# A change to a kernel

A Trainium2 kernel in raw Bass. Each change is traced through the code before it is run; then its result is given, and at the end why.

## The inputs

From the reference program:

~~~python
kernel_name = 'mk_adj_resnorm_d2_adj_r2_b4ab22'
_drawn_inputs = setup_inputs
def setup_inputs(seed: int=0):
    np.random.seed(seed)
    _w = jnp.asarray
    def _rec_inputs():
        import jax
        import jax.numpy as jnp
        _gk = jax.random.key(seed)
        x = -0.0002928 + 1 * jax.random.normal(jax.random.fold_in(_gk, 1), (8, 1024, 128), jnp.float32)
        _w = (1.0 + jnp.arange(1024, dtype=jnp.float32)) ** (-0.5)
        _w = _w / _w.mean()
        _pij = jnp.clip(0.00390625 * _w[:, None] * _w[None, :], 0.0, 1.0)
        _a = jax.random.uniform(jax.random.fold_in(_gk, 2), (1024, 1024)) < _pij
        adj = _a.astype(jnp.int32)
        return (x, adj)
    x, adj = _rec_inputs()
    def _L0_gnn_setup():
        import jax, jax.numpy as jnp
        import numpy as np
        NEG_BIG = -9000000000000000.0
        key = jax.random.key(seed)
        k1, k2, k3, k4 = jax.random.split(key, 4)
        bs, N, Fin, Fout = (8, 1024, 128, 128)
        x = jax.random.normal(k1, (bs, N, Fin), dtype=jnp.float32)
        adj = jax.random.randint(k2, (N, N), 0, 2, dtype=jnp.int32)
        W = jax.random.normal(k3, (Fin, Fout), dtype=jnp.float32) * (1.414 / np.sqrt(Fin))
        a = jax.random.normal(k4, (2 * Fout, 1), dtype=jnp.float32) * 0.1
        return {'x': x, 'adj': adj, 'W': W, 'a': a}
    _L0_gnn_all = _L0_gnn_setup()
    _L0_gnn_in = {k: v for k, v in _L0_gnn_all.items() if k in ('W', 'a')}
    del _L0_gnn_all
    def _L1_gnn_setup():
        import jax, jax.numpy as jnp
        import numpy as np
        ALPHA = 0.2
        EPS = 1e-06
        key = jax.random.key(seed)
        ks = jax.random.split(key, 8)
        B, N, D, H = (2, 1024, 128, 8)
        dh = D // H
        x = jax.random.normal(ks[0], (B, N, D), dtype=jnp.float32)
        adj = jax.random.randint(ks[1], (N, N), 0, 2, dtype=jnp.int32)
        adj = jnp.maximum(adj, jnp.eye(N, dtype=jnp.int32))
        p = jax.random.uniform(ks[2], (B, N, N), dtype=jnp.float32)
        prior = p / jnp.sum(p, axis=-1, keepdims=True)
        W = jax.random.normal(ks[3], (H, D, dh), dtype=jnp.float32) * (1.0 / np.sqrt(D))
        a_src = jax.random.normal(ks[4], (H, dh), dtype=jnp.float32) * (1.0 / np.sqrt(dh))
        a_dst = jax.random.normal(ks[5], (H, dh), dtype=jnp.float32) * (1.0 / np.sqrt(dh))
        beta_tilde = jnp.ones((), dtype=jnp.float32)
        W_out = jax.random.normal(ks[6], (D, D), dtype=jnp.float32) * (1.0 / np.sqrt(D))
        return {'x': x, 'adj': adj, 'prior': prior, 'W': W, 'a_src': a_src, 'a_dst': a_dst, 'beta_tilde': beta_tilde, 'W_out': W_out}
    _L1_gnn_all = _L1_gnn_setup()
    _L1_gnn_in = {k: v for k, v in _L1_gnn_all.items() if k in ('W', 'a_src', 'a_dst', 'beta_tilde', 'W_out')}
    del _L1_gnn_all
    return {'x': x, 'adj': adj, 'L0_gnn_W': _L0_gnn_in['W'], 'L0_gnn_a': _L0_gnn_in['a'], 'L1_gnn_W': _L1_gnn_in['W'], 'L1_gnn_a_src': _L1_gnn_in['a_src'], 'L1_gnn_a_dst': _L1_gnn_in['a_dst'], 'L1_gnn_beta_tilde': _L1_gnn_in['beta_tilde'], 'L1_gnn_W_out': _L1_gnn_in['W_out']}
def setup_inputs(seed=0):
    import zlib
    import numpy as np
    out = dict(_drawn_inputs(seed))
    spreads = {}
    factors = {}
    for name, (base, spread) in spreads.items():
        noise = np.random.default_rng([zlib.crc32(name.encode()), seed]).standard_normal(out[name].shape)
        drawn = base * np.exp(spread * noise) if base else spread * noise
        out[name] = jnp.asarray(drawn.astype(out[name].dtype))
    for name, factor in factors.items():
        out[name] = (out[name] * factor).astype(out[name].dtype)
    return out
~~~

## The kernel

This version passes the check below. Parts that the changes do not touch are left out, as marked.

~~~python
import concourse.bass as bass
from concourse import mybir
from contextlib import ExitStack
F32 = mybir.dt.float32
BF16 = mybir.dt.bfloat16
U8 = mybir.dt.uint8
FP8 = mybir.dt.float8e4
I32 = mybir.dt.int32
ALU = mybir.AluOpType
ACT = mybir.ActivationFunctionType
AX = mybir.AxisListType
RMAX = bass.bass_isa.ReduceOp.max
P = 128
BS, N, D, H = 8, 1024, 128, 8
NT = N // P
DH = D // H
NH = BS * H
KW = DH + 1
VW = 2 * KW
SLOPE = 0.2
LN_EPS = 1e-5
LOG_EPS = 1e-6
STEEP = 2.0 ** 60
EDGE_SHIFT = 5
EDGE_BYTE = 1 << EDGE_SHIFT
EDGE = 0.125
AC = (5, 6)
ACT_X1T, ACT_PROJ = 3, 5
DVE_PROJ = 6
PE_X1T = 5
class Links:
    def __init__(self, eng, sem, per):
        self.eng, self.sem, self.per = eng, sem, per
    def begin(self, b):
        self.b, self.k = b, 0
    def link(self, ins):
        self.k += 1
        ins.then_inc(self.sem, 1)
        self.eng.wait_ge(self.sem, self.b * self.per + self.k)
    def end(self):
        assert self.k == self.per, (self.k, self.per)
def gnn_kernel(nc, x, adj, w0, a0, w1, a_src, a_dst, beta, w_out, out):
    ctx = ExitStack()
    with ctx:
        def sb(name, shape, dt=F32, where=ctx):
            return where.enter_context(nc.sbuf_tensor(name, shape, dt))
        def sem(name):
            return ctx.enter_context(nc.semaphore(name))
        x1_dram = nc.dram_tensor("x1_scratch", (BS, N, D), F32, kind="Internal").ap()
        es_dram = nc.dram_tensor("es_scratch", (NH, N), F32, kind="Internal").ap()
# ... lines 51 to 65 left out
        BD = sb("BD", [P, NT, NH, 2])
# ... lines 67 to 77 left out
        mv = sb("mv", [P, NT, 2])
        rstd = sb("rstd", [P, NT])
        rstd_e = sb("rstd_e", [P, NT])
        lneps = sb("lneps", [P, NT])
        mhalf = sb("mhalf", [P, NT])
        rden = sb("rden", [P, NT * H])
        rslope = sb("rslope", [P, 1])
        idle = sb("idle", [P, 1])
# ... lines 86 to 91 left out
        x1b = sb("x1b", [P, NT, D], F32, L0)
# ... lines 93 to 95 left out
        hp = sb("hp", [P, NT, D], F32, L0)
# ... lines 97 to 104 left out
        adj_in = [Pt[1][:, s, :].bitcast(I32) for s in range(4)]
        Gi = [Pt[1][:, 4, s * 512:(s + 1) * 512].bitcast(BF16) for s in range(2)]
# ... lines 107 to 115 left out
        C = [sb(f"C{q}", [P, NT, N], U8) for q in range(2)]
        srow = [sb(f"srow{q}", [P, N]) for q in range(4)]
        Hm = [sb(f"Hm{q}", [P, NT, N], FP8) for q in range(2)]
        V = [sb(f"V{q}", [P, NT, VW, 3]) for q in range(4)]
# ... lines 120 to 124 left out
        yout = sb("yout", [P, NT, D])
        XT = ctx.enter_context(nc.psum_tensor("XT", [P, 1024], F32))
        HH = ctx.enter_context(nc.psum_tensor("HH", [P, 3, 512], F32))
        OUT = ctx.enter_context(nc.psum_tensor("OUT", [P, 3, 512], F32))
# ... lines 129 to 131 left out
        TP = XT
        OPb = [HH[:, 2, :], OUT[:, 2, :]]
        def third(t, w):
            return [(t[:, 0:2, 0:3 * w].rearrange("p k (t w) -> p k t w", w=w), 0, 6),
                    (t[:, 2, 0:2 * w].rearrange("p (t w) -> p t w", w=w), 6, 8)]
        adj_ld = [sem(f"adj_ld{s}") for s in range(4)]
        w_ld, const_ok = sem("w_ld"), sem("const_ok")
        gi_ok, gT_ps, gt_ok, gtn_ok = sem("gi_ok"), sem("gT_ps"), sem("gt_ok"), sem("gtn_ok")
# ... lines 140 to 143 left out
        xr0_ld = [sem(f"xr0_ld{q}") for q in range(2)]
        xT_ps, xT_ok, h_ps, s1_ps = sem("xT_ps"), sem("xT_ok"), sem("h_ps"), sem("s1_ps")
        h_ok, mx_ok, gmx_ok, s2_ok, bd_lnk, R_ok = [sem(n) for n in
            ("h_ok", "mx_ok", "gmx_ok", "s2_ok", "bd_lnk", "R_ok")]
        relu_ok, P_ok, out_ps, out_rd, min_ok, elu_ok = [sem(n) for n in
            ("relu_ok", "P_ok", "out_ps", "out_rd", "min_ok", "elu_ok")]
        mv_ok, x1_ok, x1_st, x1T_ps, x1T_ok = [sem(n) for n in
            ("mv_ok", "x1_ok", "x1_st", "x1T_ps", "x1T_ok")]
        xp_ps, xp_ok, ed_ok, es_ps, es_ok, es_st = [sem(n) for n in
            ("xp_ps", "xp_ok", "ed_ok", "es_ps", "es_ok", "es_st")]
        f_lnk, m_lnk, n_lnk, p_lnk, pf_lnk, pm_lnk = [sem(n) for n in
            ("f_lnk", "m_lnk", "n_lnk", "p_lnk", "pf_lnk", "pm_lnk")]
        pad_ok, cmp_ok = sem("pad_ok"), sem("cmp_ok")
# ... lines 157 to 161 left out
        hc_ok, hT_ps, hT_ok, op_ps, op_rd, y_ok, y_st, xres_ld = [sem(n) for n in
            ("hc_ok", "hT_ps", "hT_ok", "op_ps", "op_rd", "y_ok", "y_st", "xres_ld")]
        k_lnk, t_lnk, mv1_ok, pt_lnk = [sem(n) for n in ("k_lnk", "t_lnk", "mv1_ok", "pt_lnk")]
        x_t = x.rearrange("b (t p) d -> b p t d", p=P)
        x1_t = x1_dram.rearrange("b (t p) d -> b p t d", p=P)
        out_t = out.rearrange("b (t p) d -> b p t d", p=P)
        adj_t = adj.rearrange("(t p) j -> t p j", p=P)
        N_W = 8
        def l0_steps(eng, body):
            body(0, 0, 0)
            with eng.Fori(0, (BS - 2) // 2) as t:
                body(t * 2 + 1, 1, t)
                body(t * 2 + 2, 0, t + 1)
            body(BS - 1, 1, BS // 2 - 1)
        def is_first(b):
            return isinstance(b, int) and b == 0
        def is_last(b):
            return isinstance(b, int) and b == BS - 1
        block = ctx.enter_context(nc.Block())
        @block.sync
        def _(sp):
            sp.dma_start(wraw, w0).then_inc(w_ld, 16)
            sp.dma_start(W1[:, 0:D].rearrange("d (h f) -> d h f", h=H),
                         w1.rearrange("h d f -> d h f")).then_inc(w_ld, 16)
            for k in range(2):
                sp.dma_start(a1c[:, k:k + 1], a0[k * P:(k + 1) * P, :]).then_inc(w_ld, 16)
            sp.dma_start(asb, a_src.rearrange("h f -> (h f)").partition_broadcast(P)).then_inc(w_ld, 16)
            sp.dma_start(adb, a_dst.rearrange("h f -> (h f)").partition_broadcast(P)).then_inc(w_ld, 16)
            sp.dma_start(woraw, w_out).then_inc(w_ld, 16)
            sp.dma_start(lp[:], beta.partition_broadcast(P)).then_inc(w_ld, 16)
            sp.dma_start(xin[0][:], x_t[0]).then_inc(xin_ld[0], 16)
            for t in range(NT):
                if t >= 4:
                    sp.wait_ge(gi_ok, t - 3)
                sp.dma_start(adj_in[t % 4], adj_t[t]).then_inc(adj_ld[t % 4], 16)
            sp.dma_start(xin[1][:], x_t[1]).then_inc(xin_ld[1], 16)
            for q in range(2):
                sp.dma_start(xres0[q][:], x_t[q]).then_inc(xr0_ld[q], 16)
            def load_in(b, q):
                sp.wait_ge(xT_ps, b + 1)
                sp.dma_start(xin[q][:], x_t[bass.ds(b + 2, 1)].rearrange("o p t d -> (o p) t d")
                             if not isinstance(b, int) else x_t[b + 2]).then_inc(xin_ld[q], 16)
            def load_res(b, q):
                sp.dma_start(xres0[q][:], x_t[bass.ds(b + 2, 1)].rearrange("o p t d -> (o p) t d")
                             if not isinstance(b, int) else x_t[b + 2]).then_inc(xr0_ld[q], 16)
            def store_es(b):
                sp.wait_ge(es_ok, b + 1)
                sp.dma_start(es_dram[bass.ds(b * H, H), :], es_row[:]).then_inc(es_st, 16)
            def store_x1(b):
                sp.wait_ge(x1_ok, b + 1)
                sp.dma_start(x1_t[bass.ds(b, 1)].rearrange("o p t d -> (o p) t d")
                             if not isinstance(b, int) else x1_t[b], x1b[:]).then_inc(x1_st, 16)
            load_in(0, 0)
            with sp.Fori(0, 2) as t:
                for b, q in ((t * 2 + 1, 1), (t * 2 + 2, 0)):
                    load_in(b, q)
                    store_x1(b - 1)
                    load_res(b - 1, 1 - q)
                    store_es(b - 1)
            load_in(5, 1)
            store_x1(4)
            load_res(4, 0)
            store_es(4)
            store_x1(5)
            load_res(5, 1)
            store_es(5)
            store_x1(6)
            sp.wait_ge(es_st, 16)
            sp.wait_ge(cmp_ok, 1)
            sp.wait_ge(out_ps, BS - 1)
            def load_row(b, h):
                n = b * H + h
                if not (isinstance(b, int) and n < 4):
                    sp.wait_ge(ccmp_a, n - 3)
                    sp.wait_ge(ccmp_v, n - 3)
                sp.dma_start(srow[h % 4][:], es_dram[bass.ds(n, 1), :].rearrange("o n -> (o n)")
                             .partition_broadcast(P)).then_inc(srow_ld[h % 4], 16)
# ... lines 239 to 245 left out
            for h in range(4, H):
                load_row(0, h)
            sp.wait_ge(es_st, 16 * BS)
            with sp.Fori(1, BS) as b:
                for h in range(H):
                    load_row(b, h)
        @block.gpsimd
        def _(pool):
# ... lines 254 to 265 left out
                pool.memset(crow0[q][:], 0.0).then_inc(set_lnk, 1)
            pool.wait_ge(set_lnk, 4)
            for q in range(2):
                pool.memset(crow0[q][0:1, 0, D:D + 1], float(N))
                pool.memset(hA[q][:, :, D:D + 1], 1.0)
            pool.memset(emptyb[:], 0.0).then_inc(pad_ok, 1)
            def edges(t):
                pool.wait_ge(adj_ld[t % 4], 16 * (t // 4 + 1))
                if t >= 2:
                    pool.wait_ge(gT_ps, t - 1)
                pool.tensor_scalar(Gi[t % 2], adj_in[t % 4], 0.0, EDGE, ALU.is_gt, ALU.mult).then_inc(gi_ok, 1)
            pf = Links(pool, pf_lnk, 1)
            pm = Links(pool, pm_lnk, 2)
            def front(b):
                pf.begin(b)
                pool.wait_ge(mx_ok, b + 1)
                if not is_first(b):
                    pool.wait_ge(R_ok, b)
                pool.tensor_tensor(idle[:], lneps[:, 0:1], lneps[:, 0:1], ALU.add)
                pf.link(pool.partition_all_reduce(smax[:, 1:2], smax[:, 0:1], P, RMAX))
                pool.tensor_tensor(smax[:, 2:3], smax[:, 1:2], rslope[:], ALU.mult).then_inc(gmx_ok, 1)
                pf.end()
            def normalise(links, b, ready, y, dst, done):
                links.begin(b)
                pool.wait_ge(ready, b + 1)
                links.link(pool.tensor_tensor(rstd_e[:], mv[:, :, 1], lneps[:], ALU.add))
                links.link(pool.tensor_tensor(rstd[:], rstd_e[:], mhalf[:], ALU.pow))
                pool.tensor_tensor(idle[:], lneps[:, 0:1], lneps[:, 0:1], ALU.add)
                for t in range(NT):
                    last = pool.tensor_scalar(dst[:, t, :], y[:, t, :], mv[:, t, 0:1], rstd[:, t:t + 1],
                                              ALU.subtract, ALU.mult)
                last.then_inc(done, 1)
                links.end()
            def normalise0(b):
                if not is_first(b):
                    pool.wait_ge(x1_st, b * 16)
                    pool.wait_ge(x1T_ps, b)
                normalise(pm, b, mv_ok, hp, x1b, x1_ok)
            for t in range(NT):
                if t == 2:
                    front(0)
                edges(t)
            pool.memset(csum3[:], 0.0).then_inc(set_lnk, 1)
            pool.wait_ge(set_lnk, 5)
            pool.memset(csum3[0:1, :, VW - 1, 0], float(N)).then_inc(pad_ok, 1)
            def step(b, q, _):
                if not is_last(b):
                    front(b + 1)
                if not is_first(b):
                    normalise0(b - 1)
            l0_steps(pool, step)
            normalise0(BS - 1)
            pool.wait_ge(ed_mx, 1)
            pool.partition_all_reduce(M64[:], m64[:], P, RMAX).then_inc(ed_gmx, 1)
            pool.wait_ge(head_ok, 1)
            vl = Links(pool, v_lnk, 2)
            def values(b, h):
                n = b * H + h
# ... lines 324 to 333 left out
                vl.link(pool.tensor_copy(vk[:, :, :, DH:KW].rearrange("p t k o -> p t (k o)"), bdn))
                hi = v[:].bitcast(BF16).rearrange("p t f (k u) -> p (t f) k u", u=2)[:, :, :, 1]
                w = v[:].rearrange("p t f k -> p (t f) k")
                vl.link(pool.tensor_tensor(w[:, :, 1], w[:, :, 0], hi[:, :, 0], ALU.subtract))
                pool.tensor_tensor(w[:, :, 2], w[:, :, 1], hi[:, :, 1], ALU.subtract).then_inc(V_ok, 1)
                vl.end()
            pt = Links(pool, pt_lnk, 2)
            def l1_batch(b):
                for h in range(H):
                    values(b, h)
                    if h == 5 and not is_first(b):
                        normalise(pt, b - 1, mv1_ok, yout, yout, y_ok)
            l1_batch(0)
            with pool.Fori(1, BS) as b:
                l1_batch(b)
            normalise(pt, BS - 1, mv1_ok, yout, yout, y_ok)
        @block.scalar
        def _(act):
            a = nc.scalar
            act.wait_ge(w_ld, 16 * N_W)
            act.wait_ge(const_ok, 1)
            def chain(ins, k):
                ins.then_inc(lp_lnk, 1)
                act.wait_ge(lp_lnk, k)
# ... lines 358 to 362 left out
            def negate_mask(t0, t1):
                a.activation(GtN[:, t0:t1, :], Gt[:, t0:t1, :], ACT.Copy, scale=-1.0, saturate=False)\
                 .then_inc(gtn_ok, 1)
            bdl = Links(act, bd_lnk, 3)
            def front(b, q):
                act.wait_ge(xT_ps, b + 1)
                a.activation(xT[:], XT[:], ACT.Copy, accum_out=csx[q][:]).then_inc(xT_ok, 1)
                act.wait_ge(mx_ok, b + 1)
                for v, t0, t1 in third(HH, D + 1):
                    last = a.activation(hA[q][:, t0:t1, 0:D] if t0 else
                                        hA[q][:, t0:t1, 0:D].rearrange("p (k t) d -> p k t d", k=2),
                                        v[..., 0:D], ACT.Copy)
                last.then_inc(h_ok, 1)
                act.wait_ge(s2_ok, b + 1)
                bdl.begin(b)
                bdl.link(a.activation(bd[q][:, 0:NT], s2p[:], ACT.Exp))
                bdl.link(a.activation(bd[q][:, NT:2 * NT], s2p[:], ACT.Exp, scale=SLOPE))
                bdl.link(a.activation(bd[q][:, 2 * NT:], bd[q][:, NT:2 * NT], ACT.Copy, scale=-1.0))
                bdl.end()
                act.wait_ge(s1_ps, b + 1)
                act.wait_ge(gmx_ok, b + 1)
                a.activation(Rb[:], XT[:], ACT.Exp, scale=1.0 - SLOPE, bias=smax[:, 2:3]).then_inc(R_ok, 1)
            def scores(b, q, between):
                act.wait_ge(R_ok, b + 1)
                if not (isinstance(b, int) and b < 2):
                    act.wait_ge(out_ps, b - 1)
                for c in range(NT):
                    a.activation(Pt[q][:, c, :], Rb[:], ACT.Relu, scale=bd[q][:, c:c + 1],
                                 bias=bd[q][:, 2 * NT + c:2 * NT + c + 1]).then_inc(relu_ok, 1)
                    if between and c in between:
                        between[c]()
            def copy_x1T(b):
                act.wait_ge(x1T_ps, b + 1)
                a.activation(x1T[:], XT[:], ACT.Copy, accum_out=csx1[:]).then_inc(x1T_ok, 1)
            def copy_proj(b):
                act.wait_ge(ed_ok, b + 1)
                for v, t0, t1 in third(HH, D + 2 * H):
                    o = xp[:, t0:t1, bass.ds(b * D, D)]
                    last = a.activation(o if t0 else o.rearrange("p (k t) d -> p k t d", k=2),
                                        v[..., 0:D], ACT.Copy)
                last.then_inc(xp_ok, 1)
                act.wait_ge(es_ps, b + 1)
                if not is_first(b):
                    act.wait_ge(es_st, b * 16)
                a.activation(es_row[:], XT[0:H, :], ACT.Copy).then_inc(es_ok, 1)
            def elu(b):
                act.wait_ge(min_ok, b + 1)
                a.activation(et[:], et[:], ACT.Exp).then_inc(elu_ok, 1)
            def step(b, q, _):
                if not is_last(b):
                    front(b + 1, 1 - q)
                if not is_first(b):
                    elu(b - 1)
                if is_last(b):
                    copy_x1T(b - 1)
                    copy_proj(b - 1)
                else:
                    scores(b + 1, 1 - q, None if is_first(b) else
                           {ACT_X1T: lambda: copy_x1T(b - 1), ACT_PROJ: lambda: copy_proj(b - 1)})
            front(0, 0)
            scores(0, 0, None)
            act.wait_ge(gt_ok, NT)
            act.wait_ge(w_ok, 1)
            act.wait_ge(gT_ps, NT)
            l0_steps(act, step)
            def compare(b, h):
                n = b * H + h
                act.wait_ge(srow_ld[h % 4], (b * 2 + h // 4 + 1) * 32)
                if not (isinstance(b, int) and n < 2):
                    act.wait_ge(hm_ok, n - 1)
                for c in range(AC[h % 2]):
                    last = a.activation(C[h % 2][:, c, :], srow[h % 4][:], ACT.Sigmoid, scale=STEEP,
                                        bias=cmph[h % 4][:, 0, c:c + 1])
                last.then_inc(ccmp_a, 1)
            for k in range(2):
                compare(0, k)
                negate_mask(k * 4, k * 4 + 4)
            elu(BS - 1)
            copy_x1T(BS - 1)
            copy_proj(BS - 1)
            act.wait_ge(edp_ok, 1)
            a.activation(BD[:, :, :, 0], edp[:], ACT.Exp, bias=lp[:])
            a.activation(Dexp[:], edp[:], ACT.Exp, scale=SLOPE, bias=lp[:])
            a.activation(R1[:], esm[:], ACT.Exp, scale=1.0 - SLOPE).then_inc(bexp_ok, 1)
# ... lines 447 to 449 left out
            def store_y(b):
                act.wait_ge(y_ok, b + 1)
                act.dma_start(out_t[b] if isinstance(b, int) else
                              out_t[bass.ds(b, 1)].rearrange("o p t d -> (o p) t d"), yout[:]).then_inc(y_st, 16)
            def load_res(b):
                act.dma_start(xres[:], x1_t[b] if isinstance(b, int) else
                              x1_t[bass.ds(b, 1)].rearrange("o p t d -> (o p) t d")).then_inc(xres_ld, 16)
            def l1_batch(b):
                for h in range(2 if is_first(b) else 0, H):
                    compare(b, h)
                    if h == 3 and not is_first(b):
                        copy_hT(b - 1)
                if is_first(b):
                    act.wait_ge(x1_st, 16 * BS)
                else:
                    store_y(b - 1)
                load_res(b)
# ... lines 467 to 473 left out
        def _(dve):
# ... lines 475 to 489 left out
            dve.wait_ge(lp_lnk, 5)
            v.tensor_tensor(tiny[:, 6:7], tiny[:, 2:3], tiny[:, 3:4], ALU.add).then_inc(z_lnk, 1)
            dve.wait_ge(z_lnk, 3)
            v.tensor_tensor(lp[:], tiny[:, 6:7], tiny[:, 5:6], ALU.mult).then_inc(w_ok, 1)
            def mask_copy(t):
                dve.wait_ge(gT_ps, t + 1)
                v.tensor_copy(Gt[:, :, t * P:(t + 1) * P],
                              OUT[:, t % 2, :].bitcast(BF16).rearrange("p (c i) -> p c i", c=NT), saturate=False).then_inc(gt_ok, 1)
            def mask_all():
                for t in range(NT):
                    mask_copy(t)
                dve.wait_ge(deg_ps, 1)
                dve.wait_ge(pad_ok, 1)
                v.tensor_scalar(emptyb[0:1, :], XT[0:1, :], 0.0, EDGE, ALU.is_equal, ALU.mult).then_inc(empty_ok, 1)
            def three_parts(links, src, rest, hi, mid, lo):
                links.link(v.tensor_copy(hi, src))
                links.link(v.tensor_tensor(rest, src, hi, ALU.subtract))
# ... lines 507 to 511 left out
            nl = Links(dve, n_lnk, 3)
            def front(b, q):
                fl.begin(b)
                dve.wait_ge(h_ps, b + 1)
                if not is_first(b):
                    dve.wait_ge(gmx_ok, b)
                for hv, t0, t1 in third(HH, D + 1):
                    s = s2c[:, t0:t1]
                    last = v.tensor_copy(s if t0 else s.rearrange("p (k t) -> p k t", k=2), hv[..., D])
                if not (isinstance(b, int) and b < 2):
                    dve.wait_ge(out_ps, b - 1)
                else:
                    dve.wait_ge(pad_ok, 1)
                cr = crow0[q][0:1, :, 0:D]
                fl.link(three_parts(fl, cs0_ps, csr[:], cr[:, 0], cr[:, 1], cr[:, 2]))
                v.tensor_reduce(smax[:, 0:1], s2c[:], AX.X, ALU.max).then_inc(mx_ok, 1)
                dve.wait_ge(gmx_ok, b + 1)
                if not is_first(b):
                    dve.wait_ge(R_ok, b)
                v.tensor_scalar(s2p[:], s2c[:], smax[:, 1:2], None, ALU.subtract).then_inc(s2_ok, 1)
                fl.end()
            def scores(b, q, between):
                for c in range(NT):
                    if between is not None and c == DVE_PROJ:
                        between()
                    dve.wait_ge(relu_ok, b * NT + c + 1)
                    v.scalar_tensor_tensor(Pt[q][:, c, :], Pt[q][:, c, :], bd[q][:, NT + c:NT + c + 1],
                                           Gt[:, c, :].bitcast(U8), ALU.add, ALU.mult).then_inc(P_ok, 1)
            def layernorm_stats(links, y, done):
                for t in range(NT):
                    last = v.bn_stats(stats[:, t, :], y[:, t, :])
                links.link(last)
                v.tensor_copy(idle_v[:], lneps[:, 0:1])
                for t in range(NT):
                    last = v.bn_aggr(mv[:, t, :], stats[:, t, :])
                last.then_inc(done, 1)
            def divide(b):
                ml.begin(b)
# ... lines 550 to 554 left out
                if not is_first(b):
                    dve.wait_ge(x1_ok, b)
                for o, t0, t1 in third(OUT, D + 1):
                    if t0:
# ... lines 559 to 565 left out
                dve.wait_ge(out_rd, b + 1)
                v.tensor_scalar(et[:], hp[:], 0.0, None, ALU.min).then_inc(min_ok, 1)
                ml.end()
            def finish(b, q, half):
                nl.begin(b)
                dve.wait_ge(xr0_ld[q], (half + 1) * 16)
                nl.link(v.scalar_tensor_tensor(hp[:], hp[:], 0.0, xres0[q][:], ALU.max, ALU.add))
                dve.wait_ge(elu_ok, b + 1)
                nl.link(v.scalar_tensor_tensor(hp[:], et[:], -1.0, hp[:], ALU.add, ALU.add))
                layernorm_stats(nl, hp, mv_ok)
                nl.end()
            def proj(b):
                pl.begin(b)
                dve.wait_ge(xp_ps, b + 1)
                for hv, t0, t1 in third(HH, D + 2 * H):
                    for k in range(2):
                        o = edes[:, t0:t1, k, bass.ds(b * H, H)]
                        v.tensor_copy(o if t0 else o.rearrange("p (k t) h -> p k t h", k=2),
                                      hv[..., D + k * H:D + (k + 1) * H])
                if is_first(b):
                    dve.wait_ge(pad_ok, 2)
                c3 = [csum3[0:1, bass.ds(b * H, H), KW:VW - 1, k] for k in range(3)]
                three_parts(pl, cs1_ps.rearrange("o (h f) -> o h f", h=H),
                            csr[:].rearrange("o (h f) -> o h f", h=H), *c3).then_inc(ed_ok, 1)
                edn = edes[:, :, 0, bass.ds(b * H, H)].rearrange("p t e -> p e t")
                v.tensor_scalar(cmps[:, bass.ds(b * H, H), 0, :], edn, STEEP, None, ALU.mult)
                v.tensor_scalar(cmps[:, bass.ds(b * H, H), 1, :], edn, -1.0, None, ALU.mult).then_inc(cmp_ok, 1)
                pl.end()
            def step(b, q, half):
                if not is_last(b):
                    front(b + 1, 1 - q)
                if not is_first(b):
                    finish(b - 1, 1 - q, half + q - 1)
                if is_last(b):
                    proj(b - 1)
                    compare(0, 0)
                    compare(0, 1)
                else:
                    scores(b + 1, 1 - q, None if is_first(b) else lambda: proj(b - 1))
                divide(b)
            def compare(b, h):
                n = b * H + h
                dve.wait_ge(srow_ld[h % 4], (b * 2 + h // 4 + 1) * 32)
                if not (isinstance(b, int) and n < 2):
                    dve.wait_ge(hm_ok, n - 1)
                for c in range(AC[h % 2], NT):
                    last = v.tensor_scalar(C[h % 2][:, c, :], srow[h % 4][:], cmph[h % 4][:, 1, c:c + 1], None,
                                           ALU.is_gt)
                last.then_inc(ccmp_v, 1)
            front(0, 0)
            mask_all()
            scores(0, 0, None)
            l0_steps(dve, step)
            finish(BS - 1, 1, BS // 2 - 1)
            proj(BS - 1)
            dve.wait_ge(cmp_ok, BS)
            v.tensor_reduce(m64[:], edes[:, :, 0, :].rearrange("p t e -> p e t"), AX.X, ALU.max).then_inc(ed_mx, 1)
            dve.wait_ge(ed_gmx, 1)
            mb = M64[:].unsqueeze(1).to_broadcast([P, NT, NH])
            v.tensor_tensor(edp[:], edes[:, :, 0, :], mb, ALU.subtract)
            v.tensor_tensor(esm[:], edes[:, :, 1, :], mb, ALU.add).then_inc(edp_ok, 1)
            dve.wait_ge(bexp_ok, 1)
            dve.wait_ge(out_ps, BS)
            v.tensor_scalar(BD[:, :, :, 1], Dexp[:], -1.0, None, ALU.mult).then_inc(head_ok, 1)
            kl = Links(dve, k_lnk, 3)
            tl = Links(dve, t_lnk, 1)
            def mask(b, h):
                n = b * H + h
                dve.wait_ge(ccmp_a, n + 1)
                dve.wait_ge(ccmp_v, n + 1)
                if not (isinstance(b, int) and n < 2):
                    dve.wait_ge(hd_ps, n - 1)
                v.scalar_tensor_tensor(Hm[h % 2][:].rearrange("p t n -> p (t n)").bitcast(I32),
                                       C[h % 2][:].rearrange("p t n -> p (t n)").bitcast(I32), EDGE_SHIFT,
                                       Gt[:].rearrange("p t n -> p (t n)").bitcast(I32),
                                       ALU.logical_shift_left, ALU.bitwise_and).then_inc(hm_ok, 1)
            def parts(b, h):
                n = b * H + h
                dve.wait_ge(hd_ps, n + 1)
                if h == 0 and not is_first(b):
                    dve.wait_ge(hc_ok, b)
                v.tensor_reduce(Sb[:, :, h, :].rearrange("p (k t) c -> p k t c", k=2),
                                acc[h % 2][:, :, 0:4 * VW * 3].rearrange("p k (t c s) -> p k t c s", s=3, c=VW),
                                AX.X, ALU.add).then_inc(red_ok, 1)
            def combine(b):
                kl.begin(b)
# ... lines 652 to 658 left out
                v.tensor_tensor(hc[:].rearrange("p t (h f) -> p t h f", h=H), Sb[:, :, :, 0:DH],
                                rden[:].rearrange("p (t h) -> p t h", h=H).unsqueeze(3)
                                .to_broadcast([P, NT, H, DH]), ALU.mult).then_inc(hc_ok, 1)
                kl.end()
            def finish1(b):
                tl.begin(b)
                dve.wait_ge(op_ps, b + 1)
                dve.wait_ge(xres_ld, (b + 1) * 16)
                if not is_first(b):
                    dve.wait_ge(y_st, b * 16)
                for k in range(2):
                    last = v.tensor_tensor(yout[:, 4 * k:4 * k + 4, :], OPb[k].rearrange("p (t d) -> p t d", d=D),
                                           xres[:, 4 * k:4 * k + 4, :], ALU.add)
                last.then_inc(op_rd, 1)
                dve.wait_ge(op_rd, b + 1)
                layernorm_stats(tl, yout, mv1_ok)
                tl.end()
            def l1_batch(b):
                for h in range(1, H + 1):
                    bb, hh = (b, h) if h < H else (b + 1, 0)
                    if not (is_last(b) and h == H):
                        if not (is_last(b) and h == H - 1):
                            compare(*((bb, hh + 1) if hh + 1 < H else (b + 1, 0)))
                        mask(bb, hh)
                    parts(b, h - 1)
                    if h == 4 and not is_first(b):
                        finish1(b - 1)
                combine(b)
            mask(0, 0)
            l1_batch(0)
            with dve.Fori(1, BS - 1) as b:
                l1_batch(b)
            l1_batch(BS - 1)
            finish1(BS - 1)
        @block.tensor
        def _(pe):
            mm = nc.tensor.matmul
            pe.wait_ge(const_ok, 1)
            pe.wait_ge(w_ld, 16 * N_W)
            nc.tensor.transpose(XT[:, 0:P], wraw, ident[:])
            nc.tensor.transpose(XT[:, P:2 * P], woraw, ident[:]).then_inc(wT_ps, 1)
            pe.wait_ge(wT_ok, 1)
            mm(XT[:, 2 * P:3 * P], w0T, a1r, start=True, stop=True)
            mm(XT[:, 3 * P:3 * P + 1], w0T, a1c[:, 1:2], start=True, stop=True).then_inc(wa_ps, 1)
            def tile(t, ps, w):
                return ps[:, t // 3, (t % 3) * w:(t % 3 + 1) * w]
            def transpose_x(b, q, half):
                pe.wait_ge(xin_ld[q], (half + 1) * 16)
                if not (isinstance(b, int) and b < 3):
                    pe.wait_ge(es_ok, b - 2)
                    pe.wait_ge(xp_ok, b - 2)
                if not is_first(b):
                    pe.wait_ge(R_ok, b)
                    pe.wait_ge(h_ok, b)
                for t in range(NT):
                    last = nc.tensor.transpose(XT[:, t * P:(t + 1) * P], xin[q][:, t, :], ident[:])
                last.then_inc(xT_ps, 1)
            def front(b, q):
                pe.wait_ge(xT_ok, b + 1)
                mm(cs0_ps, csx[q][:], W0[:, 0:D], start=True, stop=True)
                for t in range(NT):
                    last = mm(tile(t, HH, D + 1), xT[:, t * P:(t + 1) * P], W0[:], start=True, stop=True)
                last.then_inc(h_ps, 1)
                for k in range(2):
                    last = mm(XT[:, k * 512:(k + 1) * 512], Wa1[:], xT[:, k * 512:(k + 1) * 512],
                              start=True, stop=True)
                last.then_inc(s1_ps, 1)
            def products(b, q, t0, t1):
                if t0 == 0:
                    pe.wait_ge(P_ok, (b + 1) * NT)
                    pe.wait_ge(h_ok, b + 1)
                    if not is_first(b):
                        pe.wait_ge(out_rd, b)
                for t in range(t0, t1):
                    o = tile(t, OUT, D + 1)
                    for c in range(NT):
                        mm(o, Pt[q][:, c, t * P:(t + 1) * P], hA[q][:, c, :], start=c == 0, stop=False)
                    for k in range(3):
                        last = mm(o, emptyb[:, t * P:(t + 1) * P], crow0[q][:, k, :], start=False, stop=k == 2)
                if t1 == NT:
                    last.then_inc(out_ps, 1)
            def transpose_x1(b, fronts):
                pe.wait_ge(x1_ok, b + 1)
                pe.wait_ge(R_ok, fronts)
                pe.wait_ge(h_ok, fronts)
                for t in range(NT):
                    last = nc.tensor.transpose(XT[:, t * P:(t + 1) * P], x1b[:, t, :], ident[:])
                last.then_inc(x1T_ps, 1)
            def proj(b):
                pe.wait_ge(x1T_ok, b + 1)
                mm(cs1_ps, csx1[:], W1[:, 0:D], start=True, stop=True)
                for t in range(NT):
                    last = mm(tile(t, HH, D + 2 * H), x1T[:, t * P:(t + 1) * P], W1[:], start=True, stop=True)
                last.then_inc(xp_ps, 1)
                for k in range(2):
                    last = mm(XT[0:H, k * 512:(k + 1) * 512], W1[:, D + H:D + 2 * H],
                              x1T[:, k * 512:(k + 1) * 512], start=True, stop=True)
                last.then_inc(es_ps, 1)
            def step(b, q, half):
                if not is_last(b):
                    transpose_x(b + 1, 1 - q, half + q)
                products(b, q, 0, 1)
                if not is_last(b):
                    front(b + 1, 1 - q)
                products(b, q, 1, PE_X1T)
                if not is_first(b):
                    transpose_x1(b - 1, BS if is_last(b) else b + 2)
                products(b, q, PE_X1T, PE_X1T + 1)
                if not is_first(b):
                    proj(b - 1)
                products(b, q, PE_X1T + 1, NT)
            pe.wait_ge(w_ok, 1)
            transpose_x(0, 0, 0)
            front(0, 0)
            for t in range(NT):
                pe.wait_ge(gi_ok, t + 1)
                if t >= 2:
                    pe.wait_ge(gt_ok, t - 1)
                for c in range(NT):
                    last = nc.tensor.transpose(OUT[:, t % 2, :].bitcast(BF16)[:, c * P:(c + 1) * P],
                                               Gi[t % 2][:, c * P:(c + 1) * P], identb[:])
                last.then_inc(gT_ps, 1)
            pe.wait_ge(gt_ok, NT)
            pe.wait_ge(R_ok, 1)
            for k in range(2):
                for c in range(NT):
                    last = mm(XT[0:1, k * 512:(k + 1) * 512], ones_col[:], Gt[:, c, k * 512:(k + 1) * 512],
                              start=c == 0, stop=c == NT - 1)
            last.then_inc(deg_ps, 1)
            pe.wait_ge(empty_ok, 1)
            l0_steps(pe, step)
            transpose_x1(BS - 1, BS)
            proj(BS - 1)
            pe.wait_ge(head_ok, 1)
            pe.wait_ge(es_ok, BS)
            pe.wait_ge(xp_ok, BS)
            pe.wait_ge(out_rd, BS)
            pe.wait_ge(gtn_ok, 2)
            def head(b, h):
# ... lines 798 to 828 left out
            def l1_batch(b):
                for h in range(1, H):
                    head(b, h)
                    if not is_first(b):
                        if h == 1:
                            transposes(b - 1)
                        if h == 3:
                            out_proj(b - 1)
                if not is_last(b):
                    head(b + 1, 0)
# ... lines 839 to 845 left out
_INS = ['x', 'adj', 'L0_gnn_W', 'L0_gnn_a', 'L1_gnn_W', 'L1_gnn_a_src', 'L1_gnn_a_dst', 'L1_gnn_beta_tilde',
        'L1_gnn_W_out']
def kernel(**inputs):
# ... lines 849 to 854 left out
    for name in _INS:
# ... lines 856 to 859 left out
        args.append(nc.dram_tensor(f"in_{name}_dram", a.shape, _mybir.dt.from_np(a.dtype), kind="ExternalInput").ap())
    out = nc.dram_tensor("out_0_dram", (BS, N, D), F32, kind="ExternalOutput").ap()
# ... lines 862 to 865 left out
~~~

## The check

Each version is built for the chip and then run in the instruction-level simulator with its race detector on. The run must end, and the outputs must be finite and agree with the reference within bounds. A version can fail by a data race, a semaphore race, a deadlock, NaN or inf, wrong values, a read of memory that it has not written, or a refusal by the build. The simulator fills memory that was never written with NaN and refuses most reads of bytes that still belong to an earlier tile.

## Change 1, to the kernel above

~~~diff
--- before.py
+++ after.py
@@ -25,9 +25,9 @@
 EDGE_BYTE = 1 << EDGE_SHIFT
 EDGE = 0.125
 AC = (5, 6)
-ACT_X1T, ACT_PROJ = 3, 5
-DVE_PROJ = 6
-PE_X1T = 5
+ACT_ELU, ACT_X1T, ACT_PROJ = 1, 2, 5
+DVE_PROJ, DVE_FIN = 5, 6
+PE_X1T = 3
 class Links:
     def __init__(self, eng, sem, per):
         self.eng, self.sem, self.per = eng, sem, per
@@ -147,6 +147,7 @@
             ("h_ok", "mx_ok", "gmx_ok", "s2_ok", "bd_lnk", "R_ok")]
         relu_ok, P_ok, out_ps, out_rd, min_ok, elu_ok = [sem(n) for n in
             ("relu_ok", "P_ok", "out_ps", "out_rd", "min_ok", "elu_ok")]
+        rs_ok, rs1_ok = sem("rs_ok"), sem("rs1_ok")
         mv_ok, x1_ok, x1_st, x1T_ps, x1T_ok = [sem(n) for n in
             ("mv_ok", "x1_ok", "x1_st", "x1T_ps", "x1T_ok")]
         xp_ps, xp_ok, ed_ok, es_ps, es_ok, es_st = [sem(n) for n in
@@ -169,12 +170,16 @@
         N_W = 8
         def l0_steps(eng, body):
             body(0, 0, 0)
-            with eng.Fori(0, (BS - 2) // 2) as t:
-                body(t * 2 + 1, 1, t)
+            body(1, 1, 0)
+            with eng.Fori(0, (BS - 4) // 2) as t:
                 body(t * 2 + 2, 0, t + 1)
+                body(t * 2 + 3, 1, t + 1)
+            body(BS - 2, 0, BS // 2 - 1)
             body(BS - 1, 1, BS // 2 - 1)
         def is_first(b):
             return isinstance(b, int) and b == 0
+        def before(b, n):
+            return isinstance(b, int) and b < n
         def is_last(b):
             return isinstance(b, int) and b == BS - 1
         block = ctx.enter_context(nc.Block())
@@ -211,21 +216,22 @@
                 sp.wait_ge(x1_ok, b + 1)
                 sp.dma_start(x1_t[bass.ds(b, 1)].rearrange("o p t d -> (o p) t d")
                              if not isinstance(b, int) else x1_t[b], x1b[:]).then_inc(x1_st, 16)
-            load_in(0, 0)
-            with sp.Fori(0, 2) as t:
-                for b, q in ((t * 2 + 1, 1), (t * 2 + 2, 0)):
+            def step(b, q):
+                if not (isinstance(b, int) and b >= BS - 2):
                     load_in(b, q)
+                if not before(b, 2):
+                    store_es(b - 2)
+                if not is_first(b):
                     store_x1(b - 1)
-                    load_res(b - 1, 1 - q)
-                    store_es(b - 1)
-            load_in(5, 1)
-            store_x1(4)
-            load_res(4, 0)
-            store_es(4)
-            store_x1(5)
-            load_res(5, 1)
-            store_es(5)
-            store_x1(6)
+                    if not is_last(b):
+                        load_res(b - 1, 1 - q)
+            step(0, 0)
+            step(1, 1)
+            with sp.Fori(0, (BS - 4) // 2) as t:
+                step(t * 2 + 2, 0)
+                step(t * 2 + 3, 1)
+            step(BS - 2, 0)
+            step(BS - 1, 1)
             sp.wait_ge(es_st, 16)
             sp.wait_ge(cmp_ok, 1)
             sp.wait_ge(out_ps, BS - 1)
@@ -269,13 +275,8 @@
                 pool.memset(crow0[q][0:1, 0, D:D + 1], float(N))
                 pool.memset(hA[q][:, :, D:D + 1], 1.0)
             pool.memset(emptyb[:], 0.0).then_inc(pad_ok, 1)
-            def edges(t):
-                pool.wait_ge(adj_ld[t % 4], 16 * (t // 4 + 1))
-                if t >= 2:
-                    pool.wait_ge(gT_ps, t - 1)
-                pool.tensor_scalar(Gi[t % 2], adj_in[t % 4], 0.0, EDGE, ALU.is_gt, ALU.mult).then_inc(gi_ok, 1)
             pf = Links(pool, pf_lnk, 1)
-            pm = Links(pool, pm_lnk, 2)
+            pm = Links(pool, pm_lnk, 1)
             def front(b):
                 pf.begin(b)
                 pool.wait_ge(mx_ok, b + 1)
@@ -285,26 +286,13 @@
                 pf.link(pool.partition_all_reduce(smax[:, 1:2], smax[:, 0:1], P, RMAX))
                 pool.tensor_tensor(smax[:, 2:3], smax[:, 1:2], rslope[:], ALU.mult).then_inc(gmx_ok, 1)
                 pf.end()
-            def normalise(links, b, ready, y, dst, done):
+            def rsqrt(links, b, ready, done):
                 links.begin(b)
                 pool.wait_ge(ready, b + 1)
                 links.link(pool.tensor_tensor(rstd_e[:], mv[:, :, 1], lneps[:], ALU.add))
-                links.link(pool.tensor_tensor(rstd[:], rstd_e[:], mhalf[:], ALU.pow))
-                pool.tensor_tensor(idle[:], lneps[:, 0:1], lneps[:, 0:1], ALU.add)
-                for t in range(NT):
-                    last = pool.tensor_scalar(dst[:, t, :], y[:, t, :], mv[:, t, 0:1], rstd[:, t:t + 1],
-                                              ALU.subtract, ALU.mult)
-                last.then_inc(done, 1)
+                pool.tensor_tensor(rstd[:], rstd_e[:], mhalf[:], ALU.pow).then_inc(done, 1)
                 links.end()
-            def normalise0(b):
-                if not is_first(b):
-                    pool.wait_ge(x1_st, b * 16)
-                    pool.wait_ge(x1T_ps, b)
-                normalise(pm, b, mv_ok, hp, x1b, x1_ok)
-            for t in range(NT):
-                if t == 2:
-                    front(0)
-                edges(t)
+            front(0)
             pool.memset(csum3[:], 0.0).then_inc(set_lnk, 1)
             pool.wait_ge(set_lnk, 5)
             pool.memset(csum3[0:1, :, VW - 1, 0], float(N)).then_inc(pad_ok, 1)
@@ -312,9 +300,9 @@
                 if not is_last(b):
                     front(b + 1)
                 if not is_first(b):
-                    normalise0(b - 1)
+                    rsqrt(pm, b - 1, mv_ok, rs_ok)
             l0_steps(pool, step)
-            normalise0(BS - 1)
+            rsqrt(pm, BS - 1, mv_ok, rs_ok)
             pool.wait_ge(ed_mx, 1)
             pool.partition_all_reduce(M64[:], m64[:], P, RMAX).then_inc(ed_gmx, 1)
             pool.wait_ge(head_ok, 1)
@@ -337,16 +325,16 @@
                 vl.link(pool.tensor_tensor(w[:, :, 1], w[:, :, 0], hi[:, :, 0], ALU.subtract))
                 pool.tensor_tensor(w[:, :, 2], w[:, :, 1], hi[:, :, 1], ALU.subtract).then_inc(V_ok, 1)
                 vl.end()
-            pt = Links(pool, pt_lnk, 2)
+            pt = Links(pool, pt_lnk, 1)
             def l1_batch(b):
                 for h in range(H):
                     values(b, h)
-                    if h == 5 and not is_first(b):
-                        normalise(pt, b - 1, mv1_ok, yout, yout, y_ok)
+                    if h == 4 and not is_first(b):
+                        rsqrt(pt, b - 1, mv1_ok, rs1_ok)
             l1_batch(0)
             with pool.Fori(1, BS) as b:
                 l1_batch(b)
-            normalise(pt, BS - 1, mv1_ok, yout, yout, y_ok)
+            rsqrt(pt, BS - 1, mv1_ok, rs1_ok)
         @block.scalar
         def _(act):
             a = nc.scalar
@@ -411,14 +399,17 @@
             def step(b, q, _):
                 if not is_last(b):
                     front(b + 1, 1 - q)
-                if not is_first(b):
-                    elu(b - 1)
+                between = {}
+                if not is_first(b):
+                    between[ACT_ELU] = lambda: elu(b - 1)
+                if not before(b, 2):
+                    between[ACT_X1T] = lambda: copy_x1T(b - 2)
+                    between[ACT_PROJ] = lambda: copy_proj(b - 2)
                 if is_last(b):
-                    copy_x1T(b - 1)
-                    copy_proj(b - 1)
+                    for c in sorted(between):
+                        between[c]()
                 else:
-                    scores(b + 1, 1 - q, None if is_first(b) else
-                           {ACT_X1T: lambda: copy_x1T(b - 1), ACT_PROJ: lambda: copy_proj(b - 1)})
+                    scores(b + 1, 1 - q, between)
             front(0, 0)
             scores(0, 0, None)
             act.wait_ge(gt_ok, NT)
@@ -437,6 +428,8 @@
             for k in range(2):
                 compare(0, k)
                 negate_mask(k * 4, k * 4 + 4)
+            copy_x1T(BS - 2)
+            copy_proj(BS - 2)
             elu(BS - 1)
             copy_x1T(BS - 1)
             copy_proj(BS - 1)
@@ -497,7 +490,13 @@
                               OUT[:, t % 2, :].bitcast(BF16).rearrange("p (c i) -> p c i", c=NT), saturate=False).then_inc(gt_ok, 1)
             def mask_all():
                 for t in range(NT):
-                    mask_copy(t)
+                    dve.wait_ge(adj_ld[t % 4], 16 * (t // 4 + 1))
+                    if t >= 2:
+                        dve.wait_ge(gT_ps, t - 1)
+                    v.tensor_scalar(Gi[t % 2], adj_in[t % 4], 0, EDGE, ALU.is_gt, ALU.mult).then_inc(gi_ok, 1)
+                    if t >= 1:
+                        mask_copy(t - 1)
+                mask_copy(NT - 1)
                 dve.wait_ge(deg_ps, 1)
                 dve.wait_ge(pad_ok, 1)
                 v.tensor_scalar(emptyb[0:1, :], XT[0:1, :], 0.0, EDGE, ALU.is_equal, ALU.mult).then_inc(empty_ok, 1)
@@ -532,8 +531,8 @@
                 fl.end()
             def scores(b, q, between):
                 for c in range(NT):
-                    if between is not None and c == DVE_PROJ:
-                        between()
+                    if between and c in between:
+                        between[c]()
                     dve.wait_ge(relu_ok, b * NT + c + 1)
                     v.scalar_tensor_tensor(Pt[q][:, c, :], Pt[q][:, c, :], bd[q][:, NT + c:NT + c + 1],
                                            Gt[:, c, :].bitcast(U8), ALU.add, ALU.mult).then_inc(P_ok, 1)
@@ -574,6 +573,17 @@
                 nl.link(v.scalar_tensor_tensor(hp[:], et[:], -1.0, hp[:], ALU.add, ALU.add))
                 layernorm_stats(nl, hp, mv_ok)
                 nl.end()
+            def layernorm_scale(dst, y):
+                for t in range(NT):
+                    last = v.tensor_scalar(dst[:, t, :], y[:, t, :], mv[:, t, 0:1], rstd[:, t:t + 1],
+                                           ALU.subtract, ALU.mult)
+                return last
+            def normalise(b):
+                dve.wait_ge(rs_ok, b + 1)
+                if not is_first(b):
+                    dve.wait_ge(x1_st, b * 16)
+                    dve.wait_ge(x1T_ps, b)
+                layernorm_scale(x1b, hp).then_inc(x1_ok, 1)
             def proj(b):
                 pl.begin(b)
                 dve.wait_ge(xp_ps, b + 1)
@@ -594,14 +604,21 @@
             def step(b, q, half):
                 if not is_last(b):
                     front(b + 1, 1 - q)
-                if not is_first(b):
-                    finish(b - 1, 1 - q, half + q - 1)
+                between = {}
+                if not before(b, 2):
+                    between[DVE_PROJ] = lambda: proj(b - 2)
+                if not is_first(b):
+                    between[DVE_FIN] = lambda: finish(b - 1, 1 - q, half + q - 1)
                 if is_last(b):
-                    proj(b - 1)
+                    for c in sorted(between):
+                        between[c]()
+                else:
+                    scores(b + 1, 1 - q, between)
+                if not is_first(b):
+                    normalise(b - 1)
+                if is_last(b):
                     compare(0, 0)
                     compare(0, 1)
-                else:
-                    scores(b + 1, 1 - q, None if is_first(b) else lambda: proj(b - 1))
                 divide(b)
             def compare(b, h):
                 n = b * H + h
@@ -616,7 +633,9 @@
             mask_all()
             scores(0, 0, None)
             l0_steps(dve, step)
+            proj(BS - 2)
             finish(BS - 1, 1, BS // 2 - 1)
+            normalise(BS - 1)
             proj(BS - 1)
             dve.wait_ge(cmp_ok, BS)
             v.tensor_reduce(m64[:], edes[:, :, 0, :].rearrange("p t e -> p e t"), AX.X, ALU.max).then_inc(ed_mx, 1)
@@ -673,6 +692,9 @@
                 dve.wait_ge(op_rd, b + 1)
                 layernorm_stats(tl, yout, mv1_ok)
                 tl.end()
+            def normalise1(b):
+                dve.wait_ge(rs1_ok, b + 1)
+                layernorm_scale(yout, yout).then_inc(y_ok, 1)
             def l1_batch(b):
                 for h in range(1, H + 1):
                     bb, hh = (b, h) if h < H else (b + 1, 0)
@@ -683,6 +705,8 @@
                     parts(b, h - 1)
                     if h == 4 and not is_first(b):
                         finish1(b - 1)
+                    if h == 5 and not is_first(b):
+                        normalise1(b - 1)
                 combine(b)
             mask(0, 0)
             l1_batch(0)
@@ -690,6 +714,7 @@
                 l1_batch(b)
             l1_batch(BS - 1)
             finish1(BS - 1)
+            normalise1(BS - 1)
         @block.tensor
         def _(pe):
             mm = nc.tensor.matmul
@@ -704,9 +729,9 @@
                 return ps[:, t // 3, (t % 3) * w:(t % 3 + 1) * w]
             def transpose_x(b, q, half):
                 pe.wait_ge(xin_ld[q], (half + 1) * 16)
-                if not (isinstance(b, int) and b < 3):
-                    pe.wait_ge(es_ok, b - 2)
-                    pe.wait_ge(xp_ok, b - 2)
+                if not before(b, 4):
+                    pe.wait_ge(es_ok, b - 3)
+                    pe.wait_ge(xp_ok, b - 3)
                 if not is_first(b):
                     pe.wait_ge(R_ok, b)
                     pe.wait_ge(h_ok, b)
@@ -741,6 +766,9 @@
                 pe.wait_ge(x1_ok, b + 1)
                 pe.wait_ge(R_ok, fronts)
                 pe.wait_ge(h_ok, fronts)
+                if not is_first(b):
+                    pe.wait_ge(es_ok, b)
+                    pe.wait_ge(xp_ok, b)
                 for t in range(NT):
                     last = nc.tensor.transpose(XT[:, t * P:(t + 1) * P], x1b[:, t, :], ident[:])
                 last.then_inc(x1T_ps, 1)
@@ -761,11 +789,11 @@
                 if not is_last(b):
                     front(b + 1, 1 - q)
                 products(b, q, 1, PE_X1T)
-                if not is_first(b):
-                    transpose_x1(b - 1, BS if is_last(b) else b + 2)
+                if not before(b, 2):
+                    transpose_x1(b - 2, BS if is_last(b) else b + 2)
                 products(b, q, PE_X1T, PE_X1T + 1)
-                if not is_first(b):
-                    proj(b - 1)
+                if not before(b, 2):
+                    proj(b - 2)
                 products(b, q, PE_X1T + 1, NT)
             pe.wait_ge(w_ok, 1)
             transpose_x(0, 0, 0)
@@ -787,8 +815,9 @@
             last.then_inc(deg_ps, 1)
             pe.wait_ge(empty_ok, 1)
             l0_steps(pe, step)
-            transpose_x1(BS - 1, BS)
-            proj(BS - 1)
+            for b in (BS - 2, BS - 1):
+                transpose_x1(b, BS)
+                proj(b)
             pe.wait_ge(head_ok, 1)
             pe.wait_ge(es_ok, BS)
             pe.wait_ge(xp_ok, BS)
~~~

### Trace

1. Hunks in order.
 - Constants: `ACT_ELU, ACT_X1T, ACT_PROJ = 1, 2, 5`, `DVE_PROJ, DVE_FIN = 5, 6`, `PE_X1T = 3`.
 - Semaphores `rs_ok`, `rs1_ok` are new.
 - `l0_steps`: step 1 and step 6 leave the loop; `before(b, n)` is added.
 - Sync: a per-step function; `store_es` trails by two.
 - Pool: `edges` goes; `normalise` shrinks to `rsqrt`; the link counts of `pm` and `pt` become 1; the L1 call moves to h == 4.
 - Scalar: `elu`, `copy_x1T(b-2)`, `copy_proj(b-2)` sit inside `scores`; the tail gains batch 6.
 - Vector: builds `Gi`; runs `normalise` and `normalise1`; `proj(b-2)` and `finish(b-1)` sit inside `scores`.
 - Tensor: `transpose_x1` and `proj` trail by two; waits on `es_ok`, `xp_ok` change; the tail covers batches 6 and 7.

2. `l0_steps` by hand: (0,0,0), (1,1,0), t=0 gives (2,0,1), (3,1,1), t=1 gives (4,0,2), (5,1,2), then (6,0,3), (7,1,3). The old triples were the same. `finish(b-1, 1-q, half+q-1)`: b=1 gives (0,0,0), wait 16; b=2 gives (1,1,0), wait 16; b=7 gives (6,0,3), wait 64, the fourth load of slot 0 (batches 0, 2, 4, 6). The counts agree.

3. Sync. `load_in` runs for b=0..5, `store_x1` for 0..6, `load_res` for 0..5, `store_es` for 0..5, the old sets. `load_res(b-1)` overwrites `xres0` after `x1_ok >= b`; Vector issues `normalise(b-1)` after `finish(b-1)`, on a queue the Trainium skill calls strict FIFO, so the read precedes.

4. Mask build. Vector at t writes `Gi[t % 2]` after `adj_ld` and, for t >= 2, `gT_ps >= t-1`, then copies mask t-1. Tensor at t needs `gi_ok >= t+1` and `gt_ok >= t-1`. t=0 and t=1 start freely; mask_copy(0) needs gT 0, which needs gi 1. At t=2 Tensor needs gt 1, issued before gi 3. At t=7 it needs gt 6, given in Vector's trip 6. Sync at t=4 needs gi 1. No cycle. Scalar overwrites the aliased `Pt[1]` only after `gT_ps >= NT`. The operation reads int32 from SBUF and writes bf16 to SBUF, legal for Vector; an integer 0 beside EDGE changes no value.

5. Does removing `gi_ok` from Pool unpublish its memsets of `hA` and `crow0`? They precede the `emptyb` memset, which increments `pad_ok`; Vector's `front(0)` waits `pad_ok` 1, and Tensor later waits `empty_ok`. Covered.

6. Middle trip, step b=4. Tensor: `transpose_x(5)` waits `es_ok` and `xp_ok` 2, for batches 0 and 1, finished in step 3. `products(4)` tile 0, `front(5)`, tiles 1 and 2, then `transpose_x1(2)`: `x1_ok` 3 came from `normalise(2)` in step 3; `R_ok` 6 and `h_ok` 6 from Scalar's `front(5)`; `es_ok` 2. Scalar: relu 0 and 1, `elu(3)` with `min_ok` 4 from the step-3 divide, relu 2, `copy_x1T(2)` with `x1T_ps` 3. Tensor: tile 3, `proj(2)` gives `xp_ps` 3. Vector: chunks 0 to 4, `proj(2)` gives `ed_ok` 3; Scalar after relu 5 runs `copy_proj(2)`. Vector: chunk 5, `finish(3)`, chunks 6 and 7, `normalise(3)`, `divide(4)`. Every wait is met by earlier work.

7. PSUM. `XT`: `transpose_x(5)` follows `R_ok` 4+1=5 and the old es reads; `transpose_x1(2)` follows `R_ok` 6; the es product follows `x1T_ok`; `transpose_x(6)` follows `es_ok` 3. `HH`: `proj(2)` follows `h_ok` 6, and `front(6)` comes after `xp_ok` 3, itself after `ed_ok`. The accumulation groups in `OUT` are closed between tiles, so moving `proj` to after tile 3 splits none. The definitions of `cs0_ps` and `cs1_ps` are not printed.

8. Normalising on Vector. `mv` is written by `bn_aggr`, Pool waits `mv_ok`, and `rs_ok` returns to Vector, so the pointer scalars `mv` and `rstd` are not read early; the skill warns that same-engine issue alone would not do. Pool's next write to `rstd` needs the next `mv_ok`, issued behind these reads. `x1b` waits `x1_st` b*16 and `x1T_ps` b: for batch 3, 48 and 3, both supplied (store_x1(2) and transpose_x1(2)). `hp` is rewritten by `divide(b)` after its printed `x1_ok >= b`, set by the `normalise(b-1)` ahead of it. `rsqrt` makes one link; per is 1.

9. Batch 0's `proj` is called with symbolic `b - 2`, so `is_first` is false and the `pad_ok` 2 wait is not emitted. Can Pool's zeroing of `csum3` race with it? Pool waits `set_lnk` 5 before `front(1)`, whose `gmx_ok` 2 Vector awaits in `front(1)`, earlier than `proj(0)`. The other memset touches column VW-1, outside KW:VW-1. Ordered.

10. Last step and tail. Step 7: Scalar runs `elu(6)`, `copy_x1T(5)`, `copy_proj(5)`; Vector runs `proj(5)`, `finish(6)`, `normalise(6)`, then the compares. Sync reaches its row loads after `es_ok` 6, `x1_ok` 7, `out_ps` 7, all available. Scalar now compares before `copy_proj(6)`. If a hidden sync line stored es(6) ahead of the first rows, that would be a cycle; those lines are left out, and the printed `es_st >= 16` wait asks only for batch 0. Then Tensor `transpose_x1(6)`, Scalar `copy_x1T(6)`, Tensor `proj(6)`, Vector `proj(6)`, Scalar `copy_proj(6)` (`es_st` 96 from store 5), `elu(7)`, Vector `finish(7)`, `normalise(7)`, Tensor `transpose_x1(7)` with `es_ok` 7. It drains.

11. Could the early compare buffers overlay something live longer now? Batch 6 still needs `x1b`, `x1T`, `csx1`, `csr`, `es_row`, `xp`; batch 7 needed the same after the compares before, so that set has not grown.

12. L1. Vector runs `finish1(b-1)` at h=4; Pool has finished `values(b,4)` and runs `rsqrt`; Vector at h=5 needs head (b,4), whose values are already made, then `normalise1`. Pool's `values(b,5)` follows `rsqrt`, which needs nothing later. `y_ok` still comes once per batch before `store_y`. The inner lines of `values`, `head`, `combine` are left out.

13. Weighing: no printed line gives a fault. The riskiest new access is Vector's write of `x1b` one step before Tensor reads it, closed by `dve.wait_ge(x1T_ps, b)` with `x1_st`. The residue is the hidden sync order around es(6), a possible deadlock. The forecast is a pass.

Verdict before the run: it passes the check (chance of passing: 79 in 100).

### Result

The version passed the check.

## Why change 1 passed

A near version failed with a data race:

~~~text
PsumBankConflict: PSUM bank conflict (core 0): PE WRITE(XT) and the earlier Activation READ(XT) both use PSUM bank 0, partitions 0-31, and nothing orders them: the earlier instruction is Activation instruction #156 and engine PE is only synchronized with Activation instructions through #153.
Prior Instruction I-1026 : ACT Activation wait:S[es_st]>=80 out=[dt.float32@es_row_set:[[1024, 8], [1, 1024]]] in=[dt.float32@XT_set:[[1024, 8], [1, 1024]], 0, 1, 0] func=ActivationFunctionType.Copy  update:S[es_ok]++1
[cut]
~~~

From that version to this one:

~~~diff
--- before.py
+++ after.py
@@ -767,4 +767,7 @@
                 pe.wait_ge(R_ok, fronts)
                 pe.wait_ge(h_ok, fronts)
+                if not is_first(b):
+                    pe.wait_ge(es_ok, b)
+                    pe.wait_ge(xp_ok, b)
                 for t in range(NT):
                     last = nc.tensor.transpose(XT[:, t * P:(t + 1) * P], x1b[:, t, :], ident[:])
@@ -814,7 +817,4 @@
             l0_steps(pe, step)
             for b in (BS - 2, BS - 1):
-                if b == BS - 1:
-                    pe.wait_ge(es_ok, b)
-                    pe.wait_ge(xp_ok, b)
                 transpose_x1(b, BS)
                 proj(b)
~~~

The weakest place is the tail, where Tensor's `transpose_x1(6, BS)` rewrites `XT`. The last reader of `XT` is Scalar's `copy_proj(5)`, `a.activation(es_row[:], XT[0:H, :], ACT.Copy)`. Neither step 7 nor the tail runs `transpose_x`, so its `es_ok` wait is absent.

The other waits do not imply that copy. `R_ok` and `h_ok` 8 come from `front(7)` in step 6. `x1_ok` 7 follows `finish(6)`, which needs `elu_ok` 7, and Scalar issues `elu(6)` before `copy_proj(5)`. The line that holds is `pe.wait_ge(es_ok, b)`, here 6.

The near version waited in the tail only for `b == BS - 1`. Its message names the pair's earlier side: `S[es_st]>=80` is b = 5, Activation #156. Tensor knew Activation only through #153. `copy_proj` issues two `xp` copies and then the `es_row` copy, so #153 is likely `copy_x1T(5)`, known through `x1T_ok` 6. The Tensor write is likely `transpose_x1(6)`.

In the kernel before the change, the tail's `x1_ok` 8 followed `elu(7)`, issued after `copy_proj(6)`. Inside the loop, `transpose_x(b + 1)`'s wait covers batch b - 3; in step 7, `P_ok` 64 covers batch 4.

The rule is the message's, and the Trainium skill agrees: two engines need an order per PSUM bank and quadrant.

On a chip. No chip run of this version is shown, and a pass in the simulator leaves that open.

The trace in hindsight. The forecast was right. Step 7 decided the PSUM question, but it tested a middle trip, where `transpose_x(5)`'s wait already covers `es_ok` 2. The place that truly hangs on the new wait is batch 6 in step 10, which lists "Tensor `transpose_x1(6)`" without its `es_ok` 6 and cites only `es_ok` 7 for batch 7. Step 13 chose `x1b` as the riskiest access; the near run shows `XT` was riskier. The pass settles step 10's doubt about a hidden es(6) store, and the unseen overlays behind step 11, for the simulator. Steps 7, 11 and 12 rested partly on left-out lines.

To carry over. When a stage of a software pipeline is delayed by one more step, recheck each PSUM rewrite in the peeled last step and the tail, where the loop's other waits on the same reader no longer run.
